# A change to a kernel

A Trainium2 kernel in Tile. Each change is traced through the code before it is run; then its result is given, and at the end why.

## The kernel

This version passes the check below. Parts that the changes do not touch are left out, as marked.

~~~python
from contextlib import ExitStack
import concourse.bass as bass
import concourse.tile as tile
from concourse import mybir
from concourse.masks import make_identity
from concourse._compat import with_exitstack
FP = mybir.dt.float32
BF = mybir.dt.bfloat16
F8 = mybir.dt.float8e4
U8 = mybir.dt.uint8
U32 = mybir.dt.uint32
AF = mybir.ActivationFunctionType
# ... lines 13 to 15 left out
P = 128
MAGIC = 12582912.0
NEG = -1.0e30
# ... lines 19 to 47 left out
):
    nc = tc.nc
    B, S, D = x.shape
    M = mem.shape[1]
    E = wgT.shape[0]
    F = w1.shape[2]
    NT = S // P
# ... lines 55 to 59 left out
    CAP = S // E
    HALF = 512
    def pool(stack, name, bufs=1, side=None, space=None):
# ... lines 63 to 81 left out
    xs = []
    for b in range(B):
        xt = xpool.tile([P, NT, D], FP, tag=f"x{b}", name=f"x{b}")
        xs.append(xt)
# ... lines 86 to 90 left out
    gate_f0, gate_f1 = gates[:, 2:3], gates[:, 3:4]
# ... lines 92 to 107 left out
    def ln_part(b, j, tag):
# ... lines 109 to 111 left out
        nc.vector.bn_stats(bn, xs[b][:, j, :])
        nc.vector.bn_aggr(mv_of[b][:, j, :], bn)
    def tables(var, w, tag):
        lv = stat.tile([P, w], FP, tag=f"lv{w}", name=f"lv_{tag}")
        nc.scalar.activation(lv, var, AF.Ln, bias=eps_c)
        r0 = stat.tile([P, w], FP, tag=f"r0{w}", name=f"r0_{tag}", bufs=4)
        nc.scalar.activation(r0, lv, AF.Exp, scale=-0.5)
# ... lines 119 to 139 left out
    def normalise(dst, b, j, mean, rstd):
        nc.vector.tensor_scalar(
            dst, xs[b][:, j, :], mean, rstd, ALU.subtract, ALU.mult
        )
    def evacuate(i, dst, src):
        if i % 2:
            nc.vector.tensor_copy(dst, src)
        else:
            nc.scalar.copy(dst, src)
    ET = mybir.EngineType
    NQ = B * NT
    NS = NQ + E - 1
    RW = 2 * D + 4
    ROOM = NQ * P
# ... lines 154 to 160 left out
    oh_all = sortp.tile([P, NQ, E], BF, tag="oh_all", name="oh_all")
    rank_all = sortp.tile([P, NQ], FP, tag="rank_all", name="rank_all")
# ... lines 163 to 165 left out
    pos = const.tile([P, NQ], U32, tag="pos", name="pos")
# ... lines 167 to 199 left out
    def place_of(n):
        return (n // NT + 1) % B, n % NT
    back_of = {}
    def fetch_row(back, b, j):
        t = ((b - 1) % B) * NT + j
# ... lines 205 to 209 left out
    def add_row(b, j, eng):
        xt = xs[b][:, j, :]
        eng.tensor_tensor(xt, xt, back_of.pop((b, j)), ALU.add)
    row_stats = {}
    def row_0(j):
        add_row(0, j, nc.vector)
        bn = stat.tile([P, 6], FP, tag="bn", name=f"bn_r_{j}")
        nc.vector.bn_stats(bn, xs[0][:, j, :])
# ... lines 218 to 226 left out
    def ln_tile(n, tag):
        b, j = place_of(n)
        bn = sst.tile([P, 6], FP, tag="bn", name=f"bn_{tag}_{n}")
        nc.vector.bn_stats(bn, xs[b][:, j, :])
# ... lines 231 to 235 left out
        nc.scalar.activation(lv, mv[:, 1:2], AF.Ln, bias=eps_t)
        r0 = sst.tile([P, 1], FP, tag="r01", name=f"r0_{tag}_{n}")
        nc.scalar.activation(r0, lv, AF.Exp, scale=-0.5)
# ... lines 239 to 245 left out
    def normalise_tile(dst, n, mv, rstd):
        b, j = place_of(n)
        nc.vector.tensor_scalar(
            dst, xs[b][:, j, :], mv[:, 0:1], rstd, ALU.subtract, ALU.mult
        )
    with ExitStack() as st:
        rawp = pool(st, "raw")
        wk = pool(st, "a_work", bufs=2)
# ... lines 254 to 259 left out
        scale0 = 1.0 / float(D) ** 0.5
# ... lines 261 to 265 left out
        def load_x(p):
            b = place_of(p * NT)[0]
            nc.sync.dma_start(out=xs[b], in_=x[b].rearrange("(t p) d -> p t d", p=P))
        def load_memT(p):
# ... lines 270 to 272 left out
            )
            nc.sync.dma_start(out=t, in_=memT[b].rearrange("(k p) m -> p k m", p=P))
            mk8 = wk.tile([P, M], U8, tag="mk8", name=f"mk8_{b}", bufs=1)
            nc.sync.dma_start(out=mk8, in_=mask[b : b + 1, :].to_broadcast([P, M]))
            mem_of[p] = [t, None, mk8, None, None]
        def load_first():
            b = place_of(0)[0]
            x_0 = x[b].rearrange("(t p) d -> p t d", p=P)
            memT_0 = memT[b].rearrange("(k p) m -> p k m", p=P)
            mem_0 = mem[b].rearrange("(c p) d -> p c d", p=P)
            mk8 = wk.tile([P, M], U8, tag="mk8", name=f"mk8_{b}", bufs=1)
            nc.scalar.dma_start(out=mk8, in_=mask[b : b + 1, :].to_broadcast([P, M]))
            t = memp.tile([P, NK, M], FP, tag="memT", name=f"memT_{b}", bufs=1)
            m = memp.tile([P, NM, D], FP, tag="mem", name=f"mem_{b}")
            nc.sync.dma_start(out=xs[b][:, 0, :], in_=x_0[:, 0, :])
            for h in range(M // HALF):
                for k in range(0, NK, 2):
                    nc.sync.dma_start(
                        out=t[:, k : k + 2, bass.ts(h, HALF)],
                        in_=memT_0[:, k : k + 2, bass.ts(h, HALF)],
                    )
                nc.sync.dma_start(
                    out=xs[b][:, 1 + 2 * h : min(3 + 2 * h, NT), :],
                    in_=x_0[:, 1 + 2 * h : min(3 + 2 * h, NT), :],
                )
            for c in range(0, NM, 4):
                nc.sync.dma_start(out=m[:, c : c + 4, :], in_=mem_0[:, c : c + 4, :])
            mem_of[0] = [t, m, mk8, None, None]
        def load_mem(p):
            b = place_of(p * NT)[0]
            t = memp.tile([P, NM, D], FP, tag="mem", name=f"mem_{b}")
            nc.sync.dma_start(out=t, in_=mem[b].rearrange("(c p) d -> p c d", p=P))
            mem_of[p][1] = t
# ... lines 306 to 312 stand in the diff
            nc.vector.tensor_reduce(valid, mem_of[p][2], AX.X, ALU.max)
            gv = sst.tile([P, 1], FP, tag="gv", name=f"gv_{p}")
            nc.vector.tensor_tensor(gv, valid, gate_x0, ALU.mult)
            mem_of[p][4] = gv
        def weight_load(q, eng=nc.sync):
            if q >= NWT:
                name, w = (("k", WkT), ("v", WvT), ("q", WqT), ("o", WoT))[q - NWT]
                t = w3_all[:, q % 4, :].rearrange("p (k o) -> p k o", k=NK)
                nc.sync.dma_start(out=t, in_=w.rearrange("(k p) o -> p k o", p=P))
                proj[name] = t
                return
            e, k = divmod(q, 3)
            raw = w3_all[:, q % 4, :]
            eng.dma_start(
                out=raw.rearrange("p (c f) -> p c f", c=NK),
                in_=(wgT, wuT, wdT)[k][e].rearrange("(c p) f -> p c f", p=P),
            )
            raw_of[q] = raw
        def weight_sum(q):
            asum = sst.tile([P, 1], FP, tag="asum", name=f"asum_{q}")
            junk = rawp.tile([P, NK * D], BF, tag="junk", name=f"junk_{q}", bufs=1)
            nc.scalar.activation(junk, raw_of[q], AF.Abs, accum_out=asum)
            asum_of[q] = asum
        def weight_scale(q):
            e, k = divmod(q, 3)
            tot = ps_1.tile([P, 512], FP, tag="tot", name=f"tot_{q}")
            nc.tensor.matmul(
                tot[:, 0:1], lhsT=ones, rhs=asum_of.pop(q), start=True, stop=True
            )
            m = wmean[:, k, e : e + 1]
            nc.vector.tensor_scalar(
                m, tot[:, 0:1], 1.0 / (D * D), Q_EPS, ALU.mult, ALU.max
            )
# ... lines 346 to 350 left out
        def weight_store(q):
            e, k = divmod(q, 3)
            t = rawp.tile([P, NK * D], F8, tag="tern", name=f"t_{q}", bufs=3)
            nc.scalar.activation(t, raw_of.pop(q), AF.Copy, bias=-MAGIC, saturate=False)
# ... lines 355 to 357 left out
        def prepare(n):
            mv, rstd = ln_tile(n, "a")
            xn = wk.tile([P, D], FP, tag="xn", name=f"a_xn_{n}")
            normalise_tile(xn, n, mv, rstd)
            xn_of[n] = xn
        def turn_x(n):
# ... lines 364 to 367 left out
            xnT = wk.tile([P, NK, P], FP, tag="xnT", name=f"a_xnT_{n}")
            nc.scalar.copy(xnT, tp)
# ... lines 370 to 381 left out
        def softmax(n):
            bias = mem_of[n // NT][3]
            pr = wk.tile([P, M], FP, tag="pr", name=f"a_pr_{n}")
            mx = sst.tile([P, 1], FP, tag="mx", name=f"a_mx_{n}")
            nc.vector.tensor_tensor_reduce(
                out=pr, in0=s_of.pop(n), in1=bias, scale=scale0, scalar=-3.0e38,
# ... lines 388 to 392 left out
            nc.scalar.activation(pr, pr, AF.Exp, bias=nmx, accum_out=rs)
            pr_of[n] = pr, rs
        def turn_p(n):
            pr = pr_of[n][0]
            prT = wk.tile([P, NM, P], FP, tag="prT", name=f"a_prT_{n}")
            for h in range(NM // 4):
# ... lines 399 to 401 left out
                nc.scalar.copy(prT[:, bass.ts(h, 4), :], tp)
# ... lines 403 to 414 left out
        def finish(n, o_ps):
            b, j = place_of(n)
            rr = sst.tile([P, 1], FP, tag="rr", name=f"a_rr_{n}")
            nc.vector.reciprocal(rr, pr_of.pop(n)[1])
            co = sst.tile([P, 1], FP, tag="co", name=f"a_co_{n}")
            nc.vector.tensor_tensor(co, rr, mem_of[n // NT][4], ALU.mult)
            nc.vector.scalar_tensor_tensor(
                xs[b][:, j, :], o_ps, co, xs[b][:, j, :], ALU.mult, ALU.add
            )
        def early_keys(ps, h, ks=range(NK)):
            for k in ks:
                nc.tensor.matmul(
                    ps[:, bass.ts(h, HALF)], lhsT=proj["k"][:, k, 0:P],
                    rhs=mem_of[B - 1][0][:, k, bass.ts(h, HALF)],
                    start=(k == 0), stop=(k == NK - 1),
                )
        route_of = {}
        def route_1(n):
            mv, rstd = ln_tile(n, "b")
            xn = wk.tile([P, D], FP, tag="bxn", name=f"b_xn_{n}")
            normalise_tile(xn, n, mv, rstd)
            am = sst.tile([P, 1], FP, tag="am", name=f"b_am_{n}")
            nc.vector.tensor_reduce(am, xn, AX.X, ALU.max, apply_absolute_value=True)
            route_of[n] = xn, am
        def route_2(n):
            xn, am = route_of[n]
            tp = ps_1.tile([P, NK, P], FP, tag="tpx", name=f"b_tp_{n}")
            for k in range(NK):
                nc.tensor.transpose(tp[:, k, :], xn[:, bass.ts(k, P)], ident)
            xnT = wk.tile([P, NK, P], FP, tag="bxnT", name=f"b_xnT_{n}", bufs=1)
            nc.scalar.copy(xnT, tp)
            amc = sst.tile([P, 1], FP, tag="amc", name=f"b_amc_{n}")
            nc.vector.tensor_scalar(amc, am, Q_EPS, None, ALU.max)
            ra = sst.tile([P, 1], FP, tag="ra", name=f"b_ra_{n}")
            nc.vector.reciprocal(ra, amc)
            sx = sst.tile([P, 1], FP, tag="sx", name=f"b_sx_{n}")
# ... lines 451 to 457 stand in the diff
            nc.gpsimd.tensor_scalar(rx, amc, 1.0 / 127.0, None, ALU.mult)
            nc.gpsimd.tensor_scalar(
                row[:, 2 * D : RW].bitcast(FP), rx, rx, rx, ALU.mult, ALU.mult
            )
            route_of[n] = xnT, row
        def route_3(n):
            xnT, row = route_of[n]
            lg_ps = ps_1.tile([P, 512], FP, tag="lg", name=f"b_lgp_{n}")
            for k in range(NK):
                nc.tensor.matmul(
                    lg_ps[:, 0:E], lhsT=xnT[:, k, :], rhs=rT[:, k, :],
                    start=(k == 0), stop=(k == NK - 1),
                )
            lg = sst.tile([P, E], FP, tag="lg", name=f"b_lg_{n}")
            nc.vector.tensor_copy(lg, lg_ps[:, 0:E])
            m8 = sst.tile([P, 8], FP, tag="m8", name=f"b_m8_{n}")
            nc.vector.max(m8, lg)
            i8 = sst.tile([P, 8], U32, tag="i8", name=f"b_i8_{n}")
            nc.vector.max_index(i8, m8, lg)
            idx = sst.tile([P, 1], FP, tag="idx", name=f"b_idx_{n}")
            nc.vector.tensor_copy(idx, i8[:, 0:1])
            nc.vector.tensor_scalar(oh_all[:, n, :], iota_e, idx, None, ALU.is_equal)
        def route_4(n):
            nonlocal oh_sum
            oh = oh_all[:, n, :]
            rk_ps = ps_1.tile([P, 512], FP, tag="lg", name=f"b_rkp_{n}")
            nc.tensor.matmul(
                rk_ps[:, 0:E], lhsT=earlier, rhs=oh, start=True, stop=(n == 0)
            )
            if n:
                nc.tensor.matmul(
                    rk_ps[:, 0:E], lhsT=ones_b, rhs=oh_sum, start=False, stop=True
                )
            if n == NQ - 1:
                cnt_ps = rk_ps[:, E : 2 * E]
                nc.tensor.matmul(cnt_ps, lhsT=ones_b, rhs=oh_sum, start=True, stop=False)
                nc.tensor.matmul(cnt_ps, lhsT=ones_b, rhs=oh, start=False, stop=True)
                nc.vector.tensor_copy(cnt, cnt_ps)
            else:
                total = sst.tile([P, E], BF, tag="oh_sum", name=f"b_ohsum_{n}")
                if n:
                    nc.gpsimd.tensor_tensor(total, oh_sum, oh, ALU.add)
                else:
                    nc.gpsimd.tensor_copy(total, oh)
                oh_sum = total
            mine = sst.tile([P, E], FP, tag="mine", name=f"b_mine_{n}")
            nc.vector.tensor_tensor(mine, rk_ps[:, 0:E], oh, ALU.mult)
            nc.vector.tensor_reduce(rank_all[:, n : n + 1], mine, AX.X, ALU.add)
            place = sst.tile([P, E], FP, tag="place", name=f"b_place_{n}")
            nc.vector.tensor_tensor(place, room_e, oh, ALU.mult)
            plc = sst.tile([P, 1], FP, tag="plc", name=f"b_plc_{n}")
            nc.vector.tensor_reduce(plc, place, AX.X, ALU.add)
            to = sst.tile([P, 1], U32, tag="to", name=f"b_to_{n}")
            nc.vector.tensor_tensor(to, plc, rank_all[:, n : n + 1], ALU.add)
            row = route_of.pop(n)[1]
            nc.gpsimd.indirect_dma_start(
                out=rows_d[:, :], out_offset=bass.IndirectOffsetOnAxis(ap=to[:, :], axis=0),
                in_=row[:, :], in_offset=None,
            )
        NWT = 3 * E
        def some_weights(h):
            q = h - 2
            if 0 <= q < NWT:
                weight_store(q)
            if 4 <= q + 4 < NWT + 4:
                weight_load(q + 4)
            if 0 <= q + 1 < NWT:
                weight_scale(q + 1)
            if 0 <= q + 2 < NWT:
                weight_sum(q + 2)
        load_first()
        nc.scalar.preload_act_table_set("natural_log_exp_and_others")
        prepare(0)
        set_mask(0)
        h = 0
        for n in range(-2, NQ):
            if 0 <= n < NQ:
                turn_p(n)
            if n >= 0:
                some_weights(h)
# ... lines 538 to 545 stand in the diff
                turn_x(n + 2)
            if n == -2:
                for q in range(4):
                    weight_load(q, nc.scalar)
                nc.scalar.activation(gates, graw, AF.Tanh)
                nc.scalar.preload_act_table_set("natural_log_exp_and_others")
            if n == -1:
                set_valid(0)
            if 0 <= n + 1 < NQ:
                softmax(n + 1)
            if n + 3 < NQ:
                prepare(n + 3)
            if n >= 0 and n % 4 != 3:
                some_weights(h)
                h += 1
            if n == NQ - 1:
                break
            if 0 <= n - 2 < NQ:
                route_3(n - 2)
            if 0 <= n < NQ:
# ... lines 566 to 571 stand in the diff
                load_mem((n + 5) // NT)
            if n >= 0 and (n + 4) % NT == 0 and n + 4 < NQ:
                set_mask((n + 4) // NT)
            if n >= 0 and (n + 3) % NT == 0 and n + 3 < NQ:
                set_valid((n + 3) // NT)
        n = NQ - 1
        def between(c):
            if c == 0:
                route_3(n - 2)
            elif c == 4:
                route_2(n - 1)
                route_4(n - 2)
            elif c == 5:
                route_3(n - 1)
        finish(n, readout(n, between))
        route_1(n)
        k0_ps = ps_s.tile([P, M], FP, tag="s", name="c_k_0")
        early_keys(k0_ps, 0)
        route_2(n)
        route_4(n - 1)
        early_keys(k0_ps, 1, range(0, 2))
        route_3(n)
        early_keys(k0_ps, 1, range(2, NK))
        route_4(n)
        kT_all = memp.tile([P, NK, M], FP, tag="mem", name="c_kT")
        v_all = memp.tile([P, NM, D], FP, tag="memT", name="c_v", bufs=1)
        acc_all = memp.tile([P, 4, 2, S], FP, tag="mem", name="c_acc")
        nc.scalar.activation(kT_all[:, 0, :], k0_ps, AF.Identity, bias=bk_t[:, 0:1])
    wk_t, wv_t, wq_t, wo_t = (proj[k] for k in "kvqo")
    memT_of = {0: mem_of[B - 1][0]}
    with ExitStack() as st:
        wk = pool(st, "b_work", bufs=2)
        wt_p = pool(st, "b_wt", bufs=3)
# ... lines 605 to 613 left out
        def keys_0(o, n, ps, ks=range(NK)):
# ... lines 615 to 620 left out
            if k == NK - 1:
                nc.scalar.activation(
                    kT_all[:, o, bass.ts(n, HALF)], ps, AF.Identity, bias=bk_t[:, o : o + 1]
                )
        def values_0(c, ps):
# ... lines 626 to 630 left out
            nc.scalar.copy(v_all[:, c, :], ps)
# ... lines 632 to 636 left out
        def fetch(i):
            row = wk.tile([P, RW], U8, tag="row", name=f"b_row_{i}", bufs=4)
# ... lines 639 to 699 left out
        def turn(src, tag, i, copy):
# ... lines 701 to 703 left out
            dst = wk.tile([P, NK, P], BF, tag=tag, name=f"b_{tag}_{i}")
            copy(dst, tp)
# ... lines 706 to 724 left out
        def square(i):
            r = wk.tile([P, D], FP, tag="r", name=f"b_r_{i}")
# ... lines 727 to 729 left out
        def gate(i):
            r = h_of[i]
            h = wk.tile([P, D], FP, tag="h", name=f"b_h_{i}", bufs=3)
# ... lines 733 to 745 left out
        def whole_1(i):
            h, kh = h_of[i]
            nc.scalar.activation(h, h, AF.Identity, bias=magic, scale=kh)
        def whole_2(i):
            h, _ = h_of.pop(i)
            hi = wk.tile([P, D], BF, tag="hi", name=f"b_hi_{i}", bufs=3)
# ... lines 752 to 762 left out
        def store_y(i):
            y = wk.tile([P, D], FP, tag="y", name=f"b_ys_{i}", bufs=3)
# ... lines 765 to 780 left out
        mine = small([P, NQ, E], "mine")
        nc.vector.tensor_tensor(
            mine, oh_all, off.unsqueeze(1).to_broadcast([P, NQ, E]), ALU.mult
        )
        posf = small([P, NQ], "posf")
        nc.vector.tensor_reduce(posf, mine, AX.X, ALU.add)
        nc.vector.tensor_tensor(pos, posf, rank_all, ALU.add)
        for i in range(-1, NS + 4):
# ... lines 789 to 803 left out
            if i + 1 < NS:
                row = row_of[i + 1][:, 0 : 2 * D].bitcast(BF)
                xT_of[i + 1] = turn(row, "xT", i + 1, nc.scalar.copy)
                if i == -1:
                    keys_0(1, 1, k_1b, range(2, NK))
            if hT is not None:
                down(i - 3, hT)
            if 0 <= i < NS:
                gate(i)
        keys_0(2, 0, bank("g0", "k_2a"))
        keys_0(2, 1, bank("g1", "k_2b"))
        for j in range(NT):
            back = wk.tile([P, D], FP, tag="y" if j < 3 else "h", name=f"b_back_{j}", bufs=3)
            fetch_row(back, 0, j)
        row_0(0)
        row_0(1)
        values_0(1, bank("y", "vp_1"))
        row_0(2)
        row_0(3)
        values_0(2, bank("g0", "vp_2"))
    sort_stack.close()
    with ExitStack() as st:
        big = pool(st, "c_big")
        wk = pool(st, "c_work", bufs=2)
        ps_s = ps_t = pool(st, "c_ps_r", bufs=7, space=PSUM)
        ps_o = pool(st, "c_ps_o", bufs=1, space=PSUM)
        scale1 = 1.0 / float(HD) ** 0.5
        EB = 9
        ET = mybir.EngineType
        st.enter_context(
            tc.manual_schedule(engines={ET.PE, ET.Activation, ET.DVE, ET.Pool})
        )
        NG = B * NK
# ... lines 837 to 842 stand in the diff
        for i in range(2):
            t = big.tile([P, NT, 4, HD], BF, tag=f"pc{i}", name=f"c_pc_{i}")
            nc.gpsimd.memset(t, 0.0)
            pieces.append(t)
        kT_of = {g: kT_all[:, g % NK, :] for g in range(NG)}
        qT_of, oT_of = {}, {}
        mxn_of, mT_of, e_of, acc_of, ou_of, rec_of = {}, {}, {}, {}, {}, {}
        stats_of, xn_of, xnT_of = {}, {}, {}
        o_bank = ps_o.tile([P, S], FP, tag="o", name="c_o")
        def load_memory(b):
            t = memc.tile([P, NK, M], FP, tag="memT", name=f"c_memT_{b}", bufs=1)
            nc.sync.dma_start(out=t, in_=memT[b].rearrange("(k p) m -> p k m", p=P))
            memT_of[b] = t
        def normalise_q(b, j, mean=None, rstd=None):
            if j == 0:
                xnT_of[b] = [
                    big.tile([P, 2, S], FP, tag="e", name=f"c_xnT_{b}_{i}", bufs=EB)
                    for i in range(2)
                ]
            xn_of[b, j] = wk.tile([P, D], FP, tag="xn", name=f"c_xn_{b}_{j}")
            if mean is None:
                mean, rstd = (v[:, j : j + 1] for v in stats_of[b])
            normalise(xn_of[b, j], b, j, mean, rstd)
        def turn_q(b, j):
            xn = xn_of.pop((b, j))
            tp = ps_s.tile([P, 4, P], FP, tag="s", name=f"c_tpx_{b}_{j}")
            for k in range(NK):
                nc.tensor.transpose(tp[:, k, :], xn[:, bass.ts(k, P)], ident)
            for i in range(2):
                evacuate(i, xnT_of[b][i][:, :, bass.ts(j, P)], tp[:, 2 * i : 2 * i + 2, :])
        def project_q(b):
            xnT = xnT_of.pop(b)
            for o in range(NK):
# ... lines 876 to 881 left out
                qT = big.tile([P, S], FP, tag="qT", name=f"c_qT_{b}_{o}", bufs=6)
# ... lines 883 to 889 left out
        def project_k(g, n, h=None):
# ... lines 891 to 901 left out
                return
            del open_of["k", g, n]
            nc.scalar.activation(
                kT_of[g][:, bass.ts(n, HALF)], ps, AF.Identity, bias=bk_t[:, o : o + 1]
            )
        def project_v(b, c, h=None):
            if h != 1:
                open_of["v", b, c] = ps_s.tile([P, 512], FP, tag="s", name=f"c_vp_{b}_{c}")
            ps = open_of["v", b, c]
            for k in part(h):
                nc.tensor.matmul(
                    ps, lhsT=memT_of[b][:, k, bass.ts(c, P)], rhs=wv_t[:, k, :],
                    start=(k == 0), stop=(k == NK - 1),
                )
            if h == 0:
                return
            del open_of["v", b, c]
            nc.scalar.copy(v_all[:, c, :], ps)
        def project_out(b):
            for j in range(NT):
                ps = ps_s.tile([P, 512], FP, tag="s", name=f"c_out_{b}_{j}")
                for o in range(NK):
                    nc.tensor.matmul(
                        ps, lhsT=oT_of[b * NK + o][:, bass.ts(j, P)], rhs=wo_t[:, o, :],
                        start=(o == 0), stop=(o == NK - 1),
                    )
                y = wk.tile([P, D], FP, tag="xn", name=f"c_y_{b}_{j}")
                nc.vector.tensor_tensor(y, ps, bo_t, ALU.add)
                nc.vector.scalar_tensor_tensor(
                    xs[b][:, j, :], y, gate_x1, xs[b][:, j, :], ALU.mult, ALU.add
                )
        def score_pairs(t):
            todo_t = todo_s = ()
# ... lines 935 to 941 stand in the diff
                jn, ph = divmod(ks, 2)
                j, n = divmod(jn, 2)
                if ks == 0:
                    mxn_of[gs] = stat.tile(
                        [P, NT, 4, 2], FP, tag="cmxn", name=f"c_mxn_{gs}"
                    )
                todo_s = (2 * ph, 2 * ph + 1)
            s_of, t_of = {}, {}
            for i in todo_s:
                r = slice(i * HD, (i + 1) * HD)
                s_of[i] = ps_s.tile([P, HALF], FP, tag="s", name=f"c_s_{u}_{i}")
                nc.tensor.matmul(
                    s_of[i], lhsT=qT_of[gs][r, bass.ts(j, P)],
                    rhs=kT_of[gs][r, bass.ts(n, HALF)], start=True, stop=True,
                )
            for i in todo_t:
                r = slice(i * HD, i * HD + 3)
                t_of[i] = ps_t.tile([P, S], FP, tag="s", name=f"c_t_{t}_{i}")
                nc.tensor.matmul(
                    t_of[i], lhsT=ones_bf[r, :], rhs=mT_of[g][r, :], start=True, stop=False
                )
            for i in todo_t:
                r = slice(i * HD, (i + 1) * HD)
                nc.tensor.matmul(
# ... lines 966 to 975 stand in the diff
                )
        def split_maxima(g):
            mxn, pc = mxn_of.pop(g), pieces[g % 2]
            mm = stat.tile([P, NT, 4], FP, tag="cmm", name=f"c_mm_{g}")
            nc.vector.tensor_reduce(mm, mxn, AX.X, ALU.max)
            nm = stat.tile([P, NT, 4], FP, tag="cnm", name=f"c_nm_{g}")
            nc.gpsimd.tensor_scalar(nm, mm, -1.0, None, ALU.mult)
            for i in range(3):
                nc.gpsimd.tensor_copy(pc[:, :, :, i], nm)
                if i < 2:
                    nc.gpsimd.tensor_tensor(nm, nm, pc[:, :, :, i], ALU.subtract)
        def turn_maxima(g):
            tp = ps_s.tile([P, NT, P], BF, tag="s", name=f"c_mtp_{g}")
            for j in range(NT):
                nc.tensor.transpose(
                    tp[:, j, :], pieces[g % 2][:, j].rearrange("p i d -> p (i d)"), ident_bf
                )
            mT = wk.tile([P, S], BF, tag="mT", name=f"c_mT_{g}")
            nc.scalar.copy(mT, tp.rearrange("p j q -> p (j q)"))
            mT_of[g] = mT
        def weigh(g, c, h):
            b, o = divmod(g, NK)
            hs = bass.ts(h, S // 2)
            for i in range(4):
                nc.tensor.matmul(
                    o_bank[i * HD : (i + 1) * HD, hs],
                    lhsT=v_all[:, c, bass.ts(o * 4 + i, HD)],
                    rhs=e_of[g * U + 2 * c + i // 2][:, i % 2, hs],
                    start=(c == 0 and h == 0), stop=(c == NM - 1 and h == 1),
                )
            if c == NM - 1 and h == 1:
                ou_of[g] = wk.tile([P, S], FP, tag="ou", name=f"c_ou_{g}", bufs=1)
                nc.scalar.copy(ou_of[g], o_bank)
        def last_odd(t):
            return (NG - 1) * U <= t < NG * U and t % 2
        def add_chunks(t):
            g, k = divmod(t, U)
            c, p = divmod(k, 2)
            if c % 4 == 0:
                return
            eng = nc.vector if last_odd(t) else nc.gpsimd
            if c % 4 == 1:
                acc = acc_all[:, (2 * (c // 4) + p) % 4]
                acc_of[g, c // 4, p] = acc
                eng.tensor_tensor(acc, e_of[t - 2], e_of[t], ALU.add)
# ... lines 1021 to 1026 stand in the diff
                nc.tensor.matmul(
                    ps[i * HD : (i + 1) * HD, :], lhsT=ones[:, 0:HD],
                    rhs=acc_of[g, h, i // 2][:, i % 2, :], start=True, stop=True,
# ... lines 1030 to 1040 stand in the diff
            if q == NT - 1:
                oT = big.tile([P, S], FP, tag="oT", name=f"c_oT_{g}", bufs=5)
# ... lines 1043 to 1049 stand in the diff
            nc.sync.dma_start(
                out=t[:, 1], in_=w1[0, :, 0:D].rearrange("(k p) f -> p k f", p=P)
            )
            xt = w3p.tile([P, NK, B, S], FP, tag="w3", name="d_xnT")
            return t[:, 0], t[:, 1], xt
        def normal_d(b, j, mean, rstd):
            xn = wk.tile([P, D], FP, tag="xn", name=f"d_xn_{b}_{j}")
            nc.vector.tensor_scalar(
                xn, xs[b][:, j, :], mean, rstd, ALU.subtract, ALU.mult
            )
            return xn
        def turn_d(pool_, tag, b, j, xn, eng):
            tp = pool_.tile([P, NK, P], FP, tag=tag, name=f"d_tp_{b}_{j}")
            for k in range(NK):
                nc.tensor.transpose(tp[:, k, :], xn[:, bass.ts(k, P)], ident)
            if eng is None:
                return tp
            leave_d(tp, b, j, eng)
        def leave_d(tp, b, j, eng):
            dst = d_xnT[:, :, b, bass.ts(j, P)]
            if eng is nc.scalar:
                nc.scalar.copy(dst, tp)
            else:
                nc.vector.tensor_copy(dst, tp)
        def ln_last(j):
            bn = stat.tile([P, 6], FP, tag="bn", name=f"bn_e_{j}")
            nc.vector.bn_stats(bn, xs[B - 1][:, j, :])
            mv = stat.tile([P, 2], FP, tag="mv1", name=f"mv_e_{j}", bufs=4)
            nc.vector.bn_aggr(mv, bn)
            return mv[:, 0:1], rsqrt(mv[:, 1:2], 1, f"e_{j}", nc.vector)
        def out_begin(j):
            ps = ps_s.tile([P, 512], FP, tag="s", name=f"c_out_{B - 1}_{j}")
            for o in range(NK - 1):
                nc.tensor.matmul(
                    ps, lhsT=oT_of[NG - NK + o][:, bass.ts(j, P)], rhs=wo_last[:, o, :],
# ... lines 1085 to 1087 left out
        def out_end(j):
            nc.tensor.matmul(
                out_of[j], lhsT=oT_of[NG - 1][:, bass.ts(j, P)], rhs=wo_last[:, NK - 1, :],
                start=False, stop=True,
            )
            xt = xs[B - 1][:, j, :]
            nc.vector.scalar_tensor_tensor(
                xt, out_of.pop(j), gate_x1, xt, ALU.mult, ALU.add
            )
        def divide_last(j, ps):
            q = bass.ts(j, P)
            g = NG - 1
            if j == 0:
                oT_of[g] = big.tile([P, S], FP, tag="oT", name=f"c_oT_{g}", bufs=5)
            rq = rec_of[g][:, q]
# ... lines 1103 to 1105 left out
        LEAD = AHEAD + 2
        early = {}
        for i, (f, args) in enumerate(
            [(project_v, (0, c)) for c in (5, 6, 7)] + [(project_k, (3, n)) for n in range(2)]
        ):
            for h in range(2):
                early[4 * i + 2 * h - AHEAD + 1] = (f, args, h)
# ... lines 1113 to 1115 left out
        normal_0(0)
        normal_0(1)
        turn_q(0, 0)
        project_v(0, 3)
        turn_q(0, 1)
        normal_0(2)
        normal_0(3)
        project_v(0, 4)
        turn_q(0, 2)
        turn_q(0, 3)
        bvx = big.tile([P, 2, S], FP, tag="e", name="c_bvx", bufs=EB)[:, 0, :].rearrange(
            "p (k q) -> p k q", k=NK
        )
        nc.gpsimd.tensor_copy(bvx, bv_t.unsqueeze(2).to_broadcast([P, NK, P]))
        ps = ps_s.tile([P, 512], FP, tag="s", name="c_bias")
        for k in range(NK):
            nc.tensor.matmul(
                ps, lhsT=bvx[:, k, :], rhs=wo_t[:, k, :], start=(k == 0), stop=(k == NK - 1)
            )
        nc.vector.tensor_tensor(bo_t, bo_t, ps, ALU.add)
        for t in range(-LEAD, NG * U + LAG):
            for j in range(NT):
                d = t + LEAD + NT + 1 - j
                if d % (NK * U) == 0 and 1 <= d // (NK * U) < B:
                    b = d // (NK * U)
                    normalise_q(b, j)
                d = t + LEAD + NT - j
                if d % (NK * U) == 0 and 1 <= d // (NK * U) < B:
                    turn_q(d // (NK * U), j)
            if (t + LEAD) % U == 0 and 0 <= t + LEAD < NG * U:
                g = (t + LEAD) // U
                if g % NK == 0:
                    project_q(g // NK)
# ... lines 1149 to 1155 stand in the diff
                )
            if 0 <= d < 12:
# ... lines 1158 to 1164 stand in the diff
                f(*args, h)
            for b, w, d in [(1, 4, t + LEAD)] + [(b, 8, t + 84 - b * NK * U) for b in (2, 3)]:
                if 0 <= d < 4 * w and d % w == 0:
                    back = wk.tile([P, D], FP, tag="xn", name=f"b_back_{b}_{d}")
                    fetch_row(back, b, d // w)
                if 0 <= d < 4 * w and d % w == w // 2 + 1:
                    add_row(b, d // w, nc.gpsimd)
                if w < d < 5 * w and d % w == 1:
# ... lines 1173 to 1178 stand in the diff
                add_chunks(t - 2)
            if (t + 5) % U == 0 and 0 <= (t + 5) // U < NG:
                split_maxima((t + 5) // U)
            if (t + 2) % U == 0 and 0 <= (t + 2) // U < NG:
                turn_maxima((t + 2) // U)
            if 0 <= t - LAG < NG * U:
                g, k = divmod(t - LAG, U)
# ... lines 1186 to 1198 stand in the diff
                if b < B:
                    load_memory(b)
            d = t - 24
            if d >= 0 and d % U < NT and d // U < NG - 1:
                divide(d // U, d % U)
            d = t - 29
            if 0 <= d < (NG - 1) * U and d % (NK * U) == (NK - 1) * U:
                project_out(d // (NK * U))
            if t == NG * U - 38:
                wo_last, w1_first, d_xnT = reuse_memory()
            for b, t0 in ((0, 104), (1, 168), (2, 210)):
                if t >= t0 and (t - t0) % 4 == 0 and t - t0 < 20:
                    j = (t - t0) // 4
                    if j < NT:
                        ln_part(b, j, "d")
                    else:
                        stats_of[b] = ln_stats(b, "d", nc.gpsimd)
            if t == 222:
                nc.vector.tensor_scalar(bo_t, bo_t, gate_x1, None, ALU.mult)
            d = t - (NG * U - NT)
            if 0 <= d < NT:
                xt = xs[B - 1][:, d, :]
                nc.gpsimd.tensor_tensor(xt, xt, bo_t, ALU.add)
        out_begin(0)
        ps = sum_chunks(NG - 1, 1)
        out_begin(1)
        divide_last(0, ps)
        divide_last(1, ps)
        out_end(0)
        xn = normal_d(B - 1, 0, *ln_last(0))
        out_begin(2)
        divide_last(2, ps)
        out_end(1)
        divide_last(3, ps)
        out_begin(3)
        turn_d(ps_s, "s", B - 1, 0, xn, nc.scalar)
# ... lines 1235 to 1237 left out
    with ExitStack() as st:
        wp = pool(st, "d_w", bufs=8)
        wk = pool(st, "d_work", bufs=2)
# ... lines 1241 to 1246 left out
        for j in range(1, NT):
            xn = normal_d(B - 1, j, *ln_last(j))
            turn_d(ps_t, "tp", B - 1, j, xn, (nc.vector, nc.scalar)[j % 2])
        for e in range(E):
            w1c, w2c = [], []
            for n in range(NW):
                if e == 0 and n == 0:
                    w1c.append(w1_first)
                    continue
                t = wp.tile([P, NK, FW], FP, tag="w", name=f"d_w1_{e}_{n}")
                nc.sync.dma_start(
                    out=t, in_=w1[e, :, bass.ts(n, FW)].rearrange("(k p) f -> p k f", p=P)
                )
                w1c.append(t)
            for n in range(NW):
                t = wp.tile([P, NF // NW, D], FP, tag="w", name=f"d_w2_{e}_{n}")
                nc.sync.dma_start(
                    out=t, in_=w2[e, bass.ts(n, FW), :].rearrange("(c p) d -> p c d", p=P)
                )
                w2c.append(t)
            b2_t = wk.tile([P, D], FP, tag="b2", name=f"d_b2_{e}")
            nc.gpsimd.dma_start(out=b2_t, in_=b2[e : e + 1, :].to_broadcast([P, D]))
            hT = wk.tile([P, NF, B * CAP], FP, tag="hT", name=f"d_hT_{e}")
            for f in range(NF):
                ps = ps_h.tile([P, 512], FP, tag="h", name=f"d_h_{e}_{f}")
                n, fo = divmod(f, NF // NW)
                for k in range(NK):
                    nc.tensor.matmul(
                        ps[:, 0 : B * CAP],
                        lhsT=w1c[n][:, k, bass.ts(fo, P)],
                        rhs=xnT[:, k, :, bass.ts(e, CAP)],
                        start=(k == 0), stop=(k == NK - 1),
                    )
                nc.scalar.activation(
                    hT[:, f, :], ps[:, 0 : B * CAP], AF.Gelu, bias=b1_t[:, e, f : f + 1]
                )
# ... lines 1283 to 1292 stand in the diff
                for o in ((slice(0, D // 2), slice(D // 2, D)) if last else (slice(0, D),)):
                    for f in range(NF):
                        n, fo = divmod(f, NF // NW)
                        nc.tensor.matmul(
# ... lines 1297 to 1302 stand in the diff
                            xs[b][rows, j, o], ps[i * CAP : (i + 1) * CAP, o], gate_f1[rows, :],
                            xs[b][rows, j, o], ALU.mult, ALU.add,
                        )
                        if r0 + CAP == P:
                            eng = nc.sync if e == E - 1 else nc.gpsimd
                            eng.dma_start(
                                out=out[b, bass.ts(j, P), o], in_=xs[b][:, j, o]
                            )
def kernel(**inputs):
    import numpy as np
    import concourse.bacc as bacc
    from concourse.bass_utils import run_bass_kernel_spmd
    a = {k: np.asarray(v) for k, v in inputs.items()}
    E, _, F = a["L1_ffn_w1"].shape
    arrays = {
        "x": a["x"],
        "mem": a["ctx_2048"],
        "memT": a["ctx_2048"].transpose(0, 2, 1),
        "mask": a["mask_BxS2_bk0"],
        "g_xattn": a["g_xattn"].reshape(1, -1),
        "g_ffn": a["g_ffn"].reshape(1, -1),
        "routerT": a["L0_ffn_router_w"].T,
        "wgT": a["L0_ffn_wg"].transpose(0, 2, 1),
        "wuT": a["L0_ffn_wu"].transpose(0, 2, 1),
        "wdT": a["L0_ffn_wd"].transpose(0, 2, 1),
        "WqT": a["L1_xattn_Wq"].T,
        "WkT": a["L1_xattn_Wk"].T,
        "WvT": a["L1_xattn_Wv"].T,
        "WoT": a["L1_xattn_Wo"].T,
        "bq": a["L1_xattn_bq"].reshape(-1, P).T,
        "bk": a["L1_xattn_bk"].reshape(-1, P).T,
        "bv": a["L1_xattn_bv"].reshape(-1, P).T,
        "bo": a["L1_xattn_bo"].reshape(1, -1),
# ... lines 1336 to 1351 left out
~~~

## The check

Each version is built for the chip and then run in the instruction-level simulator with its race detector on. The run must end, and the outputs must be finite and agree with the reference within bounds. A version can fail by a data race, a semaphore race, a deadlock, NaN or inf, wrong values, a read of memory that it has not written, or a refusal by the build. The simulator fills memory that was never written with NaN and refuses most reads of bytes that still belong to an earlier tile. Tile gives a tile its slot at its first write; tiles of one tag take their slots in the order in which the code first writes them, while other ready work may be reordered; a deadlock over slots is found when the kernel is built.

## Change 1, to the kernel above

~~~diff
--- before.py
+++ after.py
@@ -306,7 +306,7 @@
         def set_mask(p):
             mk8 = mem_of[p][2]
             bias = wk.tile([P, M], FP, tag="mbias", name=f"mbias_{p}")
-            nc.vector.tensor_scalar(bias, mk8, -1.0, -NEG / scale0, ALU.add, ALU.mult)
+            nc.gpsimd.tensor_scalar(bias, mk8, -1.0, -NEG / scale0, ALU.add, ALU.mult)
             mem_of[p][3] = bias
         def set_valid(p):
             valid = sst.tile([P, 1], FP, tag="valid", name=f"valid_{p}")
@@ -451,7 +451,7 @@
             nc.vector.tensor_scalar(sx, ra, 127.0, None, ALU.mult)
             row = wk.tile([P, RW], U8, tag="row", name=f"b_row_{n}", bufs=3)
             nc.vector.tensor_scalar(xn, xn, sx, MAGIC, ALU.mult, ALU.add)
-            nc.vector.tensor_scalar(
+            nc.gpsimd.tensor_scalar(
                 row[:, 0 : 2 * D].bitcast(BF), xn, -MAGIC, 127.0, ALU.add, ALU.min
             )
             rx = sst.tile([P, 1], FP, tag="rx", name=f"b_rx_{n}")
@@ -538,8 +538,6 @@
                 h += 1
             if 0 <= n - 1 < NQ:
                 route_1(n - 1)
-            if 0 <= n - 3 < NQ:
-                route_4(n - 3)
             if 0 <= n + 1 < NQ:
                 scores(n + 1)
             if n + 2 < NQ:
@@ -566,6 +564,8 @@
                 finish(n, readout(n))
             if 0 <= n - 1 < NQ:
                 route_2(n - 1)
+            if 0 <= n - 2 < NQ:
+                route_4(n - 2)
             if n >= -1 and (n + 5) % NT == 0 and n + 5 < NQ:
                 load_x((n + 5) // NT)
                 load_memT((n + 5) // NT)
@@ -837,6 +837,7 @@
         U = 16
         AHEAD = 21
         LAG = 4
+        T0 = NG * U - AHEAD + 1
         ones_bf = big.tile([P, P], BF, tag="ones_bf", name="c_ones_bf")
         nc.gpsimd.memset(ones_bf, 1.0)
         pieces = []
@@ -935,7 +936,7 @@
             if t >= 0 and t < NG * U:
                 g, k = divmod(t, U)
                 c, p = divmod(k, 2)
-                todo_t = (2 * p, 2 * p + 1)
+                todo_t = (2 * p, 2 * p + 1) if t < T0 else range(4)
             u = t + AHEAD
             if u < NG * U:
                 gs, ks = divmod(u, U)
@@ -966,10 +967,12 @@
                     t_of[i], lhsT=kT_of[g][r, bass.ts(c, P)], rhs=qT_of[g][r, :],
                     start=False, stop=True,
                 )
-            if todo_t:
-                e_of[t] = big.tile([P, 2, S], FP, tag="e", name=f"c_e_{t}", bufs=EB)
-            for i in todo_t:
-                nc.scalar.activation(e_of[t][:, i % 2, :], t_of[i], AF.Exp)
+            for m, i in enumerate(todo_t):
+                if m % 2 == 0:
+                    e_of[t + m // 2] = e_t = big.tile(
+                        [P, 2, S], FP, tag="e", name=f"c_e_{t + m // 2}", bufs=EB
+                    )
+                nc.scalar.activation(e_t[:, i % 2, :], t_of[i], AF.Exp)
             for i in todo_s:
                 nc.vector.tensor_reduce(
                     mxn_of[gs][:, j, i, n : n + 1], s_of[i], AX.X, ALU.max
@@ -1021,6 +1024,9 @@
             else:
                 acc = acc_of[g, c // 4, p]
                 eng.tensor_tensor(acc, acc, e_of[t], ALU.add)
+        def join_chunks(g, p):
+            acc = acc_of[g, 1, p]
+            nc.vector.tensor_tensor(acc, acc, acc_of[g, 0, p], ALU.add)
         def sum_chunks(g, h):
             ps = ps_s.tile([P, S], FP, tag="s", name=f"c_sum_{g}_{h}")
             for i in range(4):
@@ -1030,11 +1036,8 @@
                 )
             if h == 1 and g == NG - 1:
                 return ps
-            if h == 0:
-                rec_of[g] = wk.tile([P, S], FP, tag="rec", name=f"c_rec_{g}", bufs=1)
-                nc.scalar.copy(rec_of[g], ps)
-            else:
-                nc.vector.tensor_tensor(rec_of[g], rec_of[g], ps, ALU.add)
+            rec_of[g] = wk.tile([P, S], FP, tag="rec", name=f"c_rec_{g}", bufs=1)
+            nc.scalar.copy(rec_of[g], ps)
         def divide(g, q):
             rq = rec_of[g][:, bass.ts(q, P)]
             nc.vector.reciprocal(rq, rq)
@@ -1043,7 +1046,7 @@
                 nc.gpsimd.tensor_tensor(oT, ou_of.pop(g), rec_of[g], ALU.mult)
                 oT_of[g] = oT
         out_of, tp_of = {}, {}
-        T0 = NG * U - AHEAD + 1
+        R0 = NG * U - 33
         def reuse_memory():
             t = memc.tile([P, 2, NK, D], FP, tag="memT", name="c_wo_d_w", bufs=1)
             nc.sync.dma_start(out=t[:, 0], in_=WoT.rearrange("(k p) o -> p k o", p=P))
@@ -1149,7 +1152,7 @@
                 if g >= NK:
                     project_k(g, 0)
                     project_k(g, 1)
-            d = t - T0
+            d = t - R0
             if 2 <= d < 14:
                 leave_d(
                     tp_of.pop(d - 2), *divmod(d - 2, NT), (nc.vector, nc.scalar)[d % 2]
@@ -1158,7 +1161,7 @@
                 b, j = divmod(d, NT)
                 mean, rstd = stats_of[b]
                 xn_of[b, j] = normal_d(b, j, mean[:, j : j + 1], rstd[:, j : j + 1])
-            if t >= -AHEAD:
+            if t >= -AHEAD and (t < T0 or t % 2 == 0):
                 score_pairs(t)
             if t in early:
                 f, args, h = early[t]
@@ -1173,6 +1176,9 @@
                     ln_part(b, d // w - 1, "c")
                 if d == 4 * w + 3:
                     stats_of[b] = ln_stats(b, "c", nc.gpsimd)
+            d = t - U - 2
+            if d >= 0 and d % U < 2 and d // U < NG - 1:
+                join_chunks(d // U, d % U)
             if 0 <= t < NG * U and not last_odd(t):
                 add_chunks(t)
             if last_odd(t - 2):
@@ -1186,13 +1192,17 @@
                 if k == 0 and g % NK == 0 and g:
                     for c in range(NM):
                         project_v(g // NK, c)
-                weigh(g, k // 2, k % 2)
-            d = t - T0 - 1
+                if t < T0:
+                    weigh(g, k // 2, k % 2)
+                elif t % 2 == 0:
+                    weigh(g, k // 2, 0)
+                    weigh(g, k // 2, 1)
+            d = t - R0 - 1
             if 0 <= d < 12:
                 b, j = divmod(d, NT)
                 tp_of[d] = turn_d(ps_s, "s", b, j, xn_of.pop((b, j)), None)
             d = t - 2 * LAG
-            if 0 <= d < NG * U - 1 and d % 8 == 7:
+            if 0 <= d < NG * U - 1 and d % 8 == 7 and (d % U == 7) == (d // U == NG - 1):
                 sum_chunks(d // U, d % U // 8)
             if (t + LEAD) % (NK * U) == (NK - 1) * U and 0 <= t:
                 b = (t + LEAD) // (NK * U) + 1
@@ -1283,10 +1293,6 @@
             r0 = (e * CAP) % P
             j = (e * CAP) // P
             rows = slice(r0, r0 + CAP)
-            nc.vector.tensor_scalar(b2_t, b2_t, gate_f1, None, ALU.mult)
-            for b in range(B):
-                xt = xs[b][rows, j, :]
-                nc.vector.tensor_tensor(xt, xt, b2_t[rows, :], ALU.add)
             for half in range(B * CAP // P):
                 ps = ps_o.tile([P, D], FP, tag="o", name=f"d_o_{e}_{half}")
                 last = e == E - 1 and half == B * CAP // P - 1
@@ -1297,6 +1303,11 @@
                             ps[:, o], lhsT=hT[:, f, bass.ts(half, P)], rhs=w2c[n][:, fo, o],
                             start=(f == 0), stop=(f == NF - 1),
                         )
+                    if half == 0:
+                        nc.vector.tensor_scalar(b2_t, b2_t, gate_f1, None, ALU.mult)
+                        for b in range(B):
+                            xt = xs[b][rows, j, :]
+                            nc.vector.tensor_tensor(xt, xt, b2_t[rows, :], ALU.add)
                     for i in range(P // CAP):
                         b = half * (P // CAP) + i
                         nc.vector.scalar_tensor_tensor(
~~~

### Trace

1. The hunks, in order.
- `set_mask`: the op on `mbias` moves from `nc.vector` to `nc.gpsimd`.
- `route_2`: the write of `row[:, 0 : 2 * D]` moves to gpsimd.
- `route_4(n - 3)` at mid-iteration becomes `route_4(n - 2)` after `route_2(n - 1)` (tags `lg`, `oh_sum`, `row`).
- `T0` is defined earlier.
- `score_pairs`: from T0 on, four heads per call and two `e` tiles.
- `join_chunks` is new, on `acc_all`. `sum_chunks` writes `rec` once.
- `R0 = NG * U - 33` replaces T0 for the `normal_d`/`turn_d`/`leave_d` chain.
- The calls to `score_pairs`, `join_chunks`, `weigh` and `sum_chunks` are re-gated.
- The b2 bias add moves into the `half`/`o` loops, under `half == 0`.

2. Sizes. `stats_of` names b = 0, 1, 2 beside `B - 1`, so B = 4. The `t_of` tiles, with S fp32 in one bank, fit S = 512 and NT = 4. The slices of 512 give D = 512, NK = 4; M = 1024 and NM = 8 match U = 16. So NQ = 16, NG = 16, NG*U = 256, T0 = 236, R0 = 223. For E, `nc.vector.max(m8, lg)` fills eight values from [P, E], suggesting E at least 8. `some_weights` is called for h = 0..27 and must reach q = NWT - 1, that is h = 3E + 1, so E is at most 8. E = 8, CAP = 64.

3. Gpsimd operands. `mk8`, `bias`, `xn` and `row` are all SBUF, so the ban on GpSimd touching PSUM, which the Trainium skill states, is not met. Values: mask 0 gives -1 times 1e30*22.6, finite; mask 1 gives 0. For `row`, `xn` holds MAGIC plus an integer, so adding -MAGIC is exact and bf16 holds integers to 127. Both ops write the same bytes as before, and the Pool ops that follow write `row[:, 2 * D : RW]`, the other 4 bytes. The DMA reads both, by tracked accesses. This closes.

4. Does `mbias` or `mk8` run out of slots? `mk8` has one buffer; `mk8_1` is loaded at the bottom of n = -1, after `set_mask(0)` and `set_valid(0)`. `set_mask(2)` comes at n = 4; `mbias_0` is last read in `softmax(3)` at n = 2. No wait points forward.

5. Route order. At n = 2: `route_3(0)`, `finish(2)`, `route_2(1)`, `route_4(0)`; `oh_all[:, 0, :]` is written before it is read. Middle n = 8: `route_3(6)`, `route_2(7)`, `route_4(6)`; live rows are 6 and 7, of three slots. Last full trip n = 14: `route_4(12)`. Trip 15 breaks; the tail runs `route_4(n - 2)` = 13, then 14 and 15. Each index runs once and in order, so `oh_sum` chains correctly. Does `lg` block? Each earlier `lg` tile is read by DVE ops written before the next tile's first matmul. Closed.

6. `score_pairs` at t = 236: u = 257, so no `todo_s`; `range(4)` makes four `t_of` tiles, within seven `s` slots. `m = 0` makes `e_of[236]`, `m = 2` makes `e_of[237]`; i = 0, 1 go to the first, i = 2, 3 to the second, both halves written. T0 is even and its k is 12, so pairs stay inside a group and share c. The last call with work is t = 254, giving 254 and 255. Skipped odd t have no s work, as u reaches 256 at t = 235.

7. Do the nine `e` slots suffice with two taken at once? At even t, tiles t-4 to t+1 can still be needed: `weigh` reads t-4 and t-3 later in that iteration, and the deferred odd add for t-1, at t+1, reads back to t-3. Six are live. Earlier releases are in earlier program order. No cycle.

8. `weigh`: t = 235 does k = 231, group 14, c = 3, h = 1. t = 236 does c = 4, both halves. t = 258 does 254: c = 7, both halves, of group 15. None is lost. The start remains on c = 0, h = 0. By the Trainium skill this clears the bits of the bank across the output's quadrant, so h = 1 overwrites on its first write and adds later. The four heads use separate 32-partition quadrants. The copy to `ou` precedes the next group's start.

9. `join_chunks` for g = 0: t = 18 and 19. Group 0's last add is t = 15. Group 1 first overwrites acc 0 at t = 18 and acc 1 at t = 19, in `add_chunks` after the join in the same iteration: a WAR between DVE and Pool that Tile tracks. The joined acc 2 and 3 are read by `sum_chunks(0, 1)` at d = 15, t = 23, and overwritten at t = 26 and 27. For g = 14 the join is at 242 and 243, before the deferred DVE add of chunk 243 at iteration 245. Group 15 is excluded.

10. `sum_chunks`: for g below 15 only d%16 == 15 passes; for 15 only d = 247, t = 255, writing `rec_of[15]` from half 0. The call after the loop returns half 1, as before. `rec` has one slot: group 14 writes at 247, divides at 248 to 251; group 15 writes at 255. For group 0, writing at 23 precedes the first divide at 24.

11. R0 chain: `normal_d` at t = 223..234, `turn_d` at 224..235, `leave_d` at 225..236. Is the input ready? `project_out(2)` runs at 205; `stats_of[2]` is made at 226 and first read at 231. `reuse_memory` at 218 precedes 225. Does `d_xnT` overwrite weights still needed? The last `project_k` is at 217, `project_v` at 196, `wo_t` at 205; `out_begin` uses `wo_last`. The `xn` tag has two slots: tile d needs d-2, turned one iteration earlier. Each `tp_of` bank leaves before the next `score_pairs`, so peak `s` use fits seven.

12. b2: there are 256/128 = 2 halves. Could the split `o` loop add it twice? The split needs `half == 1`; the add needs `half == 0`. It runs once per expert, for all four b, before half 0's accumulation and before any output DMA of those rows. Rows start at 0 or 64 on both SBUF inputs, the same quadrant. `xs` is read by `ln_last` and `normal_d` earlier in program order. Closed.

13. No fault was found. The riskiest new access is the join read of acc 0 and 1 in the iteration that overwrites them; it closes because `join_chunks(d // U, d % U)` stands before `add_chunks(t)`. Residual doubt lies in the builder's acceptance of the Pool forms and in left-out pool sizes. The forecast is a pass.

Verdict before the run: it passes the check (chance of passing: 85 in 100).

### Result

The version passed the check. It also gave the right result on a Trainium2 chip.

## Why change 1 passed

A near version read memory that it had not written, or went out of bounds:

~~~text
RuntimeError: Attempt to read data for sbuf tensor c_mxn_1_4650 (id: 1235) accessed memory that's partially uninitialized
~~~

From that version to this one:

~~~diff
--- before.py
+++ after.py
@@ -968,8 +968,8 @@
                     start=False, stop=True,
                 )
-            for n, i in enumerate(todo_t):
-                if n % 2 == 0:
-                    e_of[t + n // 2] = e_t = big.tile(
-                        [P, 2, S], FP, tag="e", name=f"c_e_{t + n // 2}", bufs=EB
+            for m, i in enumerate(todo_t):
+                if m % 2 == 0:
+                    e_of[t + m // 2] = e_t = big.tile(
+                        [P, 2, S], FP, tag="e", name=f"c_e_{t + m // 2}", bufs=EB
                     )
                 nc.scalar.activation(e_t[:, i % 2, :], t_of[i], AF.Exp)
~~~

The easiest break is a name. `score_pairs` sets `j, n = divmod(jn, 2)` and, after the loop over `todo_t`, uses that `n` again in `mxn_of[gs][:, j, i, n : n + 1]`. The new loop needs a counter between the two. The line that keeps it right is `for m, i in enumerate(todo_t):`, as no later printed line of `score_pairs` reads `m`.

The near version wrote `for n, i in enumerate(todo_t):`. From t = 0 until T0 the loop has two heads, so `n` always leaves it as 1. For t < 0, `todo_t` is empty and `n` survives, which covers all of group 0 (u = 0 to 15) and u = 16 to 20 of group 1. At t = 0, u = 21 gives ks = 5, j = 1, n = 0, heads 2 and 3. Their maxima went to column 1, and column 0 was left unwritten. Group 1 is therefore the first with holes, and `split_maxima(1)` at t = 11 reads the whole tile in `nc.vector.tensor_reduce(mm, mxn, AX.X, ALU.max)`. The message names `c_mxn_1`; that this reduce is the reader is likely, since the message does not name it.

The deciding rule is Python's rebinding of a local name, from the code; the refusal of unwritten bytes is the check's rule. The near version on the chip: not run.

The trace in hindsight. The forecast was right. Steps 6 to 10 carried it: pairing, slots, joins and sums hold when recounted. Step 6 followed `m` to the right tiles but never asked whether the counter could overwrite a name used after the loop, the place where the near version broke.

Step 8 is false in "t = 235 does k = 231": `divmod(t - LAG, U)` gives k = 7, and 231 is t - LAG; its c = 3, h = 1 are right. Step 4 misnames a tile: `place_of(0)[0]` is 1, so `mk8_1` is the tile that `load_first` loads, and the one loaded at the bottom of n = -1 is the next pass's tile; the order it argues from still holds.

Step 2 inferred its shapes from use, and steps 5 and 13 rested on left-out pool sizes. The pass settles the doubt about the Pool forms and those sizes for the build and the simulator; the chip run gave the right result too.

To carry over. When an added loop introduces a counter in a long function, check that its name is not bound earlier and read after the loop. Run a trip where the loop is empty and one where it is not, because the first can hide the overwrite.
